# A change to a kernel

A Trainium2 kernel in raw Bass for eight cores. Each change is traced through the code before it is run; then its result is given, and at the end why.

## The inputs

The reference program's inputs, by name, type and shape, before any split over the cores:

~~~text
L0_attn_x: float32 [8, 256, 128]
L0_attn_Wq: float32 [16, 64, 128]
L0_attn_Wk: float32 [16, 64, 128]
L0_attn_Wv: float32 [16, 64, 128]
L0_attn_Wo: float32 [128, 1024]
L0_attn_bo: float32 [128]
L0_ffn_Wqkv: float32 [6, 128, 3072]
L0_ffn_q_scale: float32 [6, 64]
L0_ffn_k_scale: float32 [6, 64]
L0_ffn_Wo: float32 [6, 1024, 128]
L0_ffn_ln_g: float32 [6, 128]
L0_ffn_ln_b: float32 [6, 128]
L0_ffn_W1: float32 [6, 128, 682]
L0_ffn_b1: float32 [6, 682]
L0_ffn_W2: float32 [6, 341, 128]
L0_ffn_b2: float32 [6, 128]
L0_c: float32 [8, 128]
L0_wmod: float32 [128, 768]
L1_attn_Wq: float32 [128, 1024]
L1_attn_Wk: float32 [128, 1024]
L1_attn_Wv: float32 [128, 1024]
L1_attn_Wo: float32 [1024, 128]
L1_ffn_w_gate: float32 [352, 128]
L1_ffn_w_up: float32 [352, 128]
L1_ffn_w_down: float32 [128, 352]
L1_c: float32 [8, 128]
L1_wmod: float32 [128, 768]
~~~

## The kernel

This version passes the check below. Parts that the changes do not touch are left out, as marked.

~~~python
from contextlib import ExitStack
import numpy as np
import concourse.bass as bass
from concourse import mybir
ALU = mybir.AluOpType
ACT = mybir.ActivationFunctionType
AX = mybir.AxisListType
F32 = mybir.dt.float32
BF16 = mybir.dt.bfloat16
P = 128
NCORES = 8
S = 256
DH = 64
PAIRS = 8
INNER = PAIRS * P
# ... lines 16 to 22 left out
FIRST = 8
SC0 = float(np.float32(1.0) / np.float32(0.04))
FILL = 1.0e9
# ... lines 26 to 30 left out
HALF = S // 2
# ... lines 32 to 38 left out
        self.e, self.sem, self.base, self.n = e, sem, base, 0
# ... lines 40 to 43 left out
def build(nc, xT, cT, wmod, bo, w0, w1, wl, f1, f2, cols, tabs, mask, mats, wgu, wd, out):
    ctx = ExitStack()
    with ctx:
        def sb(name, shape, dt=F32):
# ... lines 48 to 50 left out
        X = sb("X", [P, S])
        R = sb("R", [P, S])
        H = sb("H", [P, S])
        WB = sb("WB", [P, 4 * INNER])
# ... lines 55 to 57 left out
        XS = sb("XS", [P, 2, 1 + S])
# ... lines 59 to 69 left out
        MOD = sb("MOD", [P, 2, 6])
        MT = sb("MT", [P, 2, 2])
        BO = sb("BO", [P, 1])
        KC = sb("KC", [P, 4])
        xc = sb("xc", [P, S])
        xq = sb("xq", [P, S])
# ... lines 76 to 87 left out
        qkT = sb("qkT", [P, PAIRS, 2, S])
        vb = sb("vb", [P, PAIRS, 2, P])
        mx = sb("mx", [P, 2, 16])
        bm = sb("bm", [P, 2, 16])
        LIM = sb("LIM", [P, 16])
        sm = sb("sm", [P, 2, 16])
        rq = sb("rq", [P, 4, 4])
        nb = sb("nb", [P, 2, 4])
        rs = sb("rs", [P, 2, 16])
# ... lines 97 to 105 left out
        s1 = share(0, 2, 1024)
        pe_ = share(2048, 2, 1024)
        pn = share(4096, 2, 1024)
        pt = lv_[:, :, :, :].rearrange("p l j d -> p (l j d)")[:, 0:8 * S].rearrange(
            "p (a h k n) -> p a h k n", a=2, h=2, k=2)
        ot = sb("ot", [P, 2, S])
# ... lines 112 to 124 left out
        PS = ctx.enter_context(nc.psum_tensor("PS", [P, 8, 512], F32))
# ... lines 126 to 138 left out
        s_cs = sem("s_cs")
# ... lines 140 to 184 left out
        g_qev = sem("g_qev")
        g_vev = sem("g_vev")
        g_sc = sem("g_sc")
        g_d = sem("g_d")
        g_mx = sem("g_mx")
        g_exp = sem("g_exp")
        g_w = sem("g_w")
        g_f = sem("g_f")
        g_dl = sem("g_dl")
        g_cp = sem("g_cp")
# ... lines 195 to 197 left out
        g_ptv = sem("g_ptv")
        g_av = sem("g_av")
        g_oev = sem("g_oev")
        g_wo = sem("g_wo")
        g_res = sem("g_res")
        l_res = sem("l_res")
        n_cen = sem("n_cen")
        n_sq = sem("n_sq")
        n_var = sem("n_var")
        n_ln = sem("n_ln")
        n_rs = sem("n_rs")
        n_xn = sem("n_xn")
        n_h = sem("n_h")
# ... lines 211 to 229 left out
        q_res = sem("q_res")
        COUNTERS = [g_av, g_d, g_exp, g_mx, g_oev, g_pn, g_pta, g_ptv, g_qev, g_qk, g_res, g_sc, g_tp,
# ... lines 232 to 237 stand in the diff
            for _ in range(times):
# ... lines 239 to 268 stand in the diff
            for j in range(2):
                chain(e.tensor_copy(MSKB[:, j, :].rearrange("p (u k) -> p u k", u=4),
                                    MSK[:, 1:2, 0:DH].broadcast_to([P, 4, DH])))
# ... lines 272 to 289 left out
        def rows_pe(e):
            e.wait_ge(n_diag, 1)
            for i in range(2):
                x = e.matmul(PS[:, 7, i * P:(i + 1) * P], MEAN, diag[:, i, :], start=True, stop=True)
            x.then_inc(n_row, 1)
        def rows_act(e):
# ... lines 296 to 322 stand in the diff
                i = e.matmul(PS[:, bank, j:j + 1], WM[:, k, j * P:(j + 1) * P], CE[:, k:k + 1],
                             start=True, stop=True)
            i.then_inc(s_m, 1)
        def mod_dve(e, chain, k, bank, a, b):
            chain(e.tensor_copy(MOD[:, k, a:b], PS[:, bank, a:b]))
            for j in range(a, b):
                g = MOD[:, k, j:j + 1]
                sg, ab = MT[:, 0:1, j // 3], MT[:, 1:2, j // 3]
                if j % 3 == 1:
                    chain(e.tensor_scalar(g, g, 1.0, None, ALU.add))
                if j % 3 == 2:
                    e.tensor_scalar(sg, g, 0.0, 2.0, ALU.is_ge, ALU.mult)
                    chain(e.scalar_tensor_tensor(out=ab, in0=g, scalar=-1.0, in1=g, op0=ALU.mult, op1=ALU.max))
# ... lines 336 to 342 stand in the diff
        WEIGHTS_STEPS = (0, 0, 0, 0, 2, 2, 2, 2, 5, 5, 4, 0, 0, 0, 0, 6)
        WEIGHTS_ABS, WEIGHTS_SIGN = (1, 7), (5, 13)
# ... lines 345 to 353 stand in the diff
        def place(n):
            l, r = divmod(n, 2 * QUADS)
            return l, r // QUADS, r % QUADS
        def rounds(order, after=()):
# ... lines 358 to 364 left out
        B_V, B_ITEM, B_WO, B_FFN = 3, (4, 5), 6, 7
        B_VALUES = B_V - 1, B_V
        def local_pe(e):
            before = dict(values=0, project_v=0, hidden=0)
            def project(n):
                l, j, g = place(n)
# ... lines 371 to 378 stand in the diff
                    e.wait_ge(s_t1, n - 1)
                x = XS[:, l % 2, j * HALF:(j + 1) * HALF]
# ... lines 381 to 385 left out
            def project_v(n):
                l, j, g = place(n)
                if g % 2 == 0:
# ... lines 389 to 391 left out
                    if before["hidden"]:
                        e.wait_ge(f_gu, 3 * before["hidden"])
                    if before["values"]:
                        e.wait_ge(s_oev, before["values"])
# ... lines 396 to 416 left out
            def scores(n):
# ... lines 418 to 431 left out
            def values(n):
                l, j, g = place(n)
                p = n % 2
                e.wait_ge(s_pt, n + 1)
# ... lines 436 to 441 stand in the diff
                before["values"] += 1
                blocks_ = [(j, b, b * DH + WIN, DH if b < 3 else WIN, b * WIN) for b in range(4)]
                if j:
                    blocks_.append((0, 3, 0, WIN, 0))
                for s, (k, b, a, w, o) in enumerate(blocks_):
                    d = b * 4 * DH + g * DH
                    for c, r, q in HEADS:
                        i = e.matmul(PS[r, B_VALUES[c], o:o + w], lv_[q, l % 2, k, d:d + DH], lpt[q, p, a:a + w],
                                     start=(s == 0), stop=(s == len(blocks_) - 1), skip_group_check=True)
                i.then_inc(s_av, 1)
            def project_out(n):
# ... lines 453 to 458 stand in the diff
                    w = 3 * INNER + (2 * g + c) * P
                    i = e.matmul(PS[:, B_WO, 0:HALF], WL[:, l % 2, w:w + P], ot[:, p, c * HALF:(c + 1) * HALF],
# ... lines 461 to 469 left out
            def variance(f):
                e.wait_ge(f_sq, f + 1)
                e.matmul(PS[:, B_FFN, HALF:2 * HALF], MEAN, c2[:, :], start=True, stop=True).then_inc(f_var, 1)
# ... lines 473 to 481 left out
            def hidden(f):
                l = f // 2
                e.wait_ge(s_vev, before["project_v"])
                if before["values"]:
                    e.wait_ge(s_oev, before["values"])
# ... lines 487 to 497 left out
                m.then_inc(f_y, 1)
# ... lines 499 to 511 stand in the diff
                if t % 2 == 0:
                    e.wait_ge(s_wb[t // 2], 32)
                c = HALVES[0]
# ... lines 515 to 517 left out
                e.matmul(PS[:, B_EARLY[t % 2], 2 * HALF:3 * HALF], H[:, c],
                         WB[:, 2 * INNER + t * P:2 * INNER + (t + 1) * P], start=True, stop=True).then_inc(s_early, 1)
# ... lines 520 to 527 left out
        def local_act(e):
            def squares(n):
# ... lines 530 to 533 left out
                e.activation(sq[:, p, :], PS[:, p, :], ACT.Square).then_inc(s_sq, 1)
            def evac_v(n):
                l, j, g = place(n)
                if g % 2 == 0:
# ... lines 538 to 541 left out
                    e.activation(v[:, :, g // 2 * P:(g // 2 + 1) * P],
                                 PS[:, B_V, :].rearrange("p (b m) -> p b m", b=4), ACT.Copy).then_inc(s_vev, 1)
# ... lines 544 to 570 left out
            def evac(n):
# ... lines 572 to 576 left out
                e.activation(ot[:, p, :].rearrange("p (c n) -> p c n", c=2), PS[:, a:b + 1, 0:HALF],
                             ACT.Copy).then_inc(s_oev, 1)
            def spread(f):
                e.wait_ge(f_cen, f + 1)
                e.activation(c2[:, :], PS[:, B_FFN, 0:HALF], ACT.Square).then_inc(f_sq, 1)
            def deviation(f):
                e.wait_ge(f_var, f + 1)
                e.activation(rstd[:, :], PS[:, B_FFN, HALF:2 * HALF], ACT.Ln, bias=KC[:, 2:3]).then_inc(f_ln, 1)
# ... lines 585 to 588 left out
            def gates(f):
# ... lines 590 to 593 left out
                for i, (o, w) in enumerate(FCH):
                    b = l * NV + C_B1G + i
                    e.activation(ga[0:w, i, :], PS[0:w, B_FFN, i * HALF:(i + 1) * HALF], ACT.Gelu,
# ... lines 597 to 605 stand in the diff
                             PS[:, B_EARLY[t % 2], 0:2 * HALF].rearrange("p (i n) -> p i n", i=2), ACT.Copy)
                e.activation(vb[:, t, 0, :], PS[:, B_EARLY[t % 2], 2 * HALF:3 * HALF], ACT.Copy).then_inc(s_eev, 1)
# ... lines 608 to 620 left out
        def local_dve(e):
# ... lines 622 to 627 left out
            def rotary(n):
# ... lines 629 to 634 left out
                e.tensor_tensor(t1[:, p, :].rearrange("p (i c n) -> p i c n", i=2, c=2),
                                PS[:, p, :].rearrange("p (i c n) -> p i c n", i=2, c=2), table,
                                ALU.mult).then_inc(s_t1, 1)
# ... lines 638 to 649 left out
            def maxima(n):
                p = n % 2
                e.wait_ge(s_sc, n + 1)
                top = PS[:, B_ITEM[n % 2], 4 * DH:4 * DH + 4]
# ... lines 654 to 664 left out
            def turn(n):
# ... lines 666 to 679 left out
            def normed(f):
# ... lines 681 to 683 left out
                e.scalar_tensor_tensor(out=scaled, in0=PS[:, B_FFN, 0:HALF],
                                       scalar=CO[:, l * NV + C_G:l * NV + C_G + 1], in1=rstd[:, :],
                                       op0=ALU.mult, op1=ALU.mult).then_inc(f_n, 1)
                e.wait_ge(f_n, f + 1)
                e.tensor_scalar(hl[:, :], scaled, CO[:, l * NV + C_B:l * NV + C_B + 1], None,
                                ALU.add).then_inc(f_h, 1)
            def gated(f):
                l = f // 2
                e.wait_ge(f_a, f + 1)
                for i, (o, w) in enumerate(FCH):
# ... lines 694 to 697 left out
                    e.scalar_tensor_tensor(out=hg[0:w, i, :], in0=PS[0:w, B_V, i * HALF:(i + 1) * HALF],
                                           scalar=CO[0:w, b:b + 1], in1=ga[0:w, i, :],
                                           op0=ALU.add, op1=ALU.mult).then_inc(f_gu, 1)
# ... lines 701 to 710 left out
            def join(n):
                e.wait_ge(f_out, 2 * DEPTH - 1 + n)
                c = HALVES[n]
# ... lines 714 to 720 stand in the diff
                    e.wait_ge(s_sc, ITEMS)
# ... lines 722 to 731 left out
        def rotary_table(e, l, i):
# ... lines 733 to 735 left out
            e.tensor_scalar(LT[:, l % 2, i, :], TAB[:, i, :], CO[:, c:c + 1], None, ALU.mult).then_inc(s_lt, 1)
        def local_pool(e):
# ... lines 738 to 740 left out
            def rotated(n):
# ... lines 742 to 748 left out
                e.tensor_tensor(x, x, table, ALU.mult).then_inc(s_t2, 1)
            def add(n):
# ... lines 751 to 755 left out
                e.tensor_tensor(qk[:, p, :], t1[:, p, :], rt[:, p, :], ALU.add).then_inc(s_add, 1)
            def divide(n):
# ... lines 758 to 761 left out
                e.tensor_tensor(pn[:, p, 0:256].rearrange("p (g k) -> p g k", g=4),
                                pe_[:, p, 0:256].rearrange("p (g k) -> p g k", g=4),
                                rs[:, p, 0:4].unsqueeze(2).broadcast_to([P, 4, DH]), ALU.mult).then_inc(s_pn, 1)
# ... lines 765 to 771 left out
        def score_bank(k, n, j):
            return 1 + (2 * n + j) % 3 if k else 2 + j
        def new_values(k):
            return PS[:, 0, S:S + P] if k else PS[:, 1, 0:S]
# ... lines 776 to 783 stand in the diff
                    e.wait_ge(s_wb[t // 2], (k + 1) * 16)
                e.wait_ge(g_qev, FIRST + n)
# ... lines 786 to 788 left out
                e.matmul(PS[:, 0, c], WB[:, t * P:(t + 1) * P], H[:, c], start=True, stop=True)
# ... lines 790 to 797 stand in the diff
                if k:
                    e.wait_ge(g_qev, FIRST + n)
                for j in range(k, 2):
                    i = e.matmul(new_values(k)[:, (j - k) * P:(j - k + 1) * P], H[:, j * P:(j + 1) * P],
                                 WB[:, 2 * INNER + t * P:2 * INNER + (t + 1) * P],
# ... lines 803 to 820 stand in the diff
                e.wait_ge(g_pta, FIRST + n)
# ... lines 822 to 866 stand in the diff
                else:
# ... lines 868 to 879 stand in the diff
                             ACT.Copy).then_inc(g_vev, 1)
            def exps(t, n):
                p = t % 2
                e.wait_ge(g_d if k else g_mx, FIRST + (2 * n + 2 if k else n + 1))
# ... lines 884 to 897 stand in the diff
            def evac_pt(t, n):
# ... lines 899 to 914 stand in the diff
                    e.activation(MOD[:, 1, :], PS[:, 0, 0:6], ACT.Copy).then_inc(s_m, 1)
                if s in WEIGHTS_ABS:
                    quant_act(e, WEIGHTS_ABS.index(s))
# ... lines 918 to 948 stand in the diff
                    e.wait_ge(g_mx, FIRST + n + 1)
# ... lines 950 to 956 stand in the diff
            def weights(t, n):
                p = t % 2
# ... lines 959 to 965 stand in the diff
                                      AX.X, ALU.add))
                chain(e.tensor_tensor_scan(ls[:, p, :], al[:, p, :], sm[:, p, :], 0.0, ALU.mult, ALU.add))
                e.reciprocal(wt[:, p, :], ls[:, p, :]).then_inc(g_w, 1)
                assert chain.n == WGHT[k], chain.n
            def evac_pt(t, n):
                p = t % 2
                if k and t < PAIRS - BY_VECTOR:
# ... lines 973 to 980 stand in the diff
                    e.wait_ge(g_f, FIRST + n - before + 1)
                    e.wait_ge(g_tp, FIRST + n - 1)
                    e.tensor_tensor(pn[:, p, :].rearrange("p (g q) -> p g q", g=16),
# ... lines 984 to 1008 stand in the diff
                    chain(e.tensor_tensor(u[:, :, 0:3], w[:, :, 0:3], a[:, :, 1:4], ALU.mult))
                    for i in (2, 1, 0):
                        j = e.tensor_tensor(w[:, :, i:i + 1], u[:, :, i:i + 1], w[:, :, i + 1:i + 2], ALU.mult)
# ... lines 1012 to 1014 left out
                    e.wait_ge(g_f, FIRST + n - before + 1)
# ... lines 1016 to 1019 left out
                e.tensor_tensor(v[0], v[1], f, ALU.mult).then_inc(g_pn, 1)
            def steps_down(t, n):
                p = t % 2
                e.wait_ge(g_mx, FIRST + n + 1)
                m = mx[:, p, :].rearrange("p (g k) -> p g k", k=4)
                e.tensor_tensor(dl[:, p, :].rearrange("p (g k) -> p g k", k=4)[:, :, 1:4],
                                m[:, :, 0:3], m[:, :, 1:4], ALU.subtract).then_inc(g_dl, 1)
            def besides(s):
# ... lines 1028 to 1031 left out
                    masks_pool(e)
                if s in WEIGHTS_SIGN:
# ... lines 1034 to 1040 stand in the diff
                return WG[:, n, :, :].rearrange("p k n -> p (k n)")
            return (WD, tok[:, 0:P], tok[:, P:S], hid[:, 0, :], hid[:, 1, :])[n - 3][:, :]
# ... lines 1043 to 1055 left out
        def quant_pool(e, n):
# ... lines 1057 to 1060 left out
            e.tensor_tensor(x, x, half, ALU.mult).then_inc(q_sp, 1)
        def quant(e, n, k):
# ... lines 1063 to 1065 left out
            done, before = q_op[p], n // 2 * (OPS - 2)
            if k == 0:
                e.wait_ge(q_abs, n + 1)
                e.tensor_reduce(scale, blocks(mag, n), AX.X, ALU.max).then_inc(done, 1)
            if k == 1:
                e.wait_ge(done, before + 1)
                e.tensor_scalar(scale, scale, 1.0 / 6.0, 1e-12, ALU.mult, ALU.max).then_inc(done, 1)
            if k == 2:
                e.wait_ge(done, before + 2)
                e.tensor_scalar(half, scale, 0.5, None, ALU.mult).then_inc(q_sc, 1)
            if k == 3:
                e.reciprocal(inverse, scale).then_inc(done, 1)
            if k == 4:
                e.wait_ge(done, before + 3)
# ... lines 1080 to 1093 left out
            if k == 13:
                e.wait_ge(done, before + 12)
                e.wait_ge(q_sp, n + 1)
                e.tensor_tensor(job(n), c, sgn[:, p, 0:w], ALU.mult).then_inc(q_q, 1)
        def fp4_pe(e):
# ... lines 1099 to 1107 left out
            for j, c in enumerate(HALVES):
                e.wait_ge(q_q, TOKENS + j + 1)
                e.transpose(PS[:, 7, c], tok[:, c], IDN).then_inc(q_t, 1)
# ... lines 1111 to 1119 left out
            for j in range(2):
# ... lines 1121 to 1128 left out
                for i, (o, w) in enumerate(QCH):
                    x = e.matmul(PS[:, 6 + j, 0:P], WDT[0:w, i, :], h3[0:w, i, j * P:(j + 1) * P],
                                 start=(i == 0), stop=(i == 2))
# ... lines 1132 to 1138 stand in the diff
            e.preload_act_table_set("silu_and_others")
            e.wait_ge(q_t, 1)
            e.activation(WGT[:, :, :], PS[:, 4:6, 0:QI], ACT.Copy).then_inc(q_wt, 1)
# ... lines 1142 to 1144 left out
            e.activation(WDT[0:w, 2, :], PS[0:w, 6, 2 * P:3 * P], ACT.Copy).then_inc(q_wt, 1)
            for j, c in enumerate(HALVES):
                e.wait_ge(q_t, 3 + j)
                e.activation(hT[:, c], PS[:, 7, c], ACT.Copy).then_inc(q_wt, 1)
# ... lines 1149 to 1154 left out
            for j in range(2):
# ... lines 1156 to 1158 left out
                e.activation(h3[0:w, 2, j * P:(j + 1) * P], PS[0:w, j, 2 * P:3 * P], ACT.Copy).then_inc(q_ev, 1)
# ... lines 1160 to 1162 left out
        def fp4_dve(e):
            def multiply(j):
                e.wait_ge(q_gu, 2 * j + 2)
                e.wait_ge(q_silu, j + 1)
                e.tensor_tensor(hid[:, j, :], PS[:, 4 + j, 0:QI], act_[:, j, :], ALU.mult).then_inc(q_mul, 1)
# ... lines 1168 to 1179 left out
            for j, c in enumerate(HALVES):
                e.wait_ge(q_y, j + 1)
                e.scalar_tensor_tensor(out=X[:, c], in0=PS[:, 6 + j, 0:P], scalar=MOD[:, 1, 5:6], in1=X[:, c],
                                       op0=ALU.mult, op1=ALU.add).then_inc(q_res, 1)
        block = ctx.enter_context(nc.Block())
        @block.sync
        def _(e):
            e.dma_start(X[:, :], xT).then_inc(s_x, 16)
# ... lines 1188 to 1212 left out
            e.dma_start(MSK[:, :], mask).then_inc(s_co, 16)
            e.dma_start(WM[:, 1, :], wmod[1]).then_inc(s_wm[1], 16)
# ... lines 1215 to 1221 stand in the diff
                e.wait_ge(s_wo, (l - 1) * 2 * QUADS)
                layer_weights(l)
                e.wait_ge(f_y, (l - 1) * 2)
                ffn_weights(l)
            for j, c in enumerate(HALVES):
                e.wait_ge(q_res, j + 1)
                e.dma_start(out[:, c], X[:, c]).then_inc(s_out, 16)
            e.wait_ge(s_out, 32)
        @block.tensor
        def _(e):
# ... lines 1232 to 1238 left out
            e.wait_ge(s_m, 1)
            mod_pe(e, 0, (0, 1), 2)
# ... lines 1241 to 1256 stand in the diff
            tokens_pe(e)
            fp4_pe(e)
        @block.scalar
        def _(e):
            e.preload_act_table_set("natural_log_exp_and_others")
            e.wait_ge(s_ct, 16)
            e.activation(CE[:, :], CT[:, :], ACT.Exp, scale=-1.0).then_inc(s_c, 1)
            e.wait_ge(s_kc, 1)
# ... lines 1265 to 1275 stand in the diff
            fp4_act(e)
# ... lines 1277 to 1293 left out
        def _(e):
# ... lines 1295 to 1302 left out
            e.tensor_tensor(CE[:, :], CT[:, :], CR[:, :], ALU.mult).then_inc(s_m, 1)
# ... lines 1304 to 1308 left out
            e.wait_ge(s_bo, 16)
# ... lines 1310 to 1319 stand in the diff
def _tables():
    half = np.arange(0, DH, 2, dtype=np.float32)
    inv = (np.float32(1.0) / np.float32(10000.0) ** (half / np.float32(DH))).astype(np.float32)
    tok = np.arange(S, dtype=np.float32)
    freq = np.concatenate([tok[:, None] * inv[None, :]] * 2, -1)
    base = ((half + np.float32(0.4 * DH)) / np.float32(1.4 * DH)).astype(np.float32)
# ... lines 1326 to 1384 left out
~~~

## The check

Each version is built for the chip and then run in the instruction-level simulator with its race detector on. The run must end, and the outputs must be finite and agree with the reference within bounds. A version can fail by a data race, a semaphore race, a deadlock, NaN or inf, wrong values, a read of memory that it has not written, or a refusal by the build. The simulator fills memory that was never written with NaN and refuses most reads of bytes that still belong to an earlier tile. The race detector takes semaphore waits and drains, with what follows from them, as order. Queue order serves between TensorE's matmuls and transposes, except in the row-tile case below; on another engine it does not order a compute instruction's write after an earlier compute instruction's read, whatever the distance. It also counts as data races, when nothing orders them, two engines on one PSUM bank and 32-partition quadrant, reads included; two matmuls from different row tiles of one tiling mode into one bank and quadrant; and two Pool instructions in which different Q7 cores both read or both write the same 16 partitions, the cores being counted from each operand's start partition. A wait on an engine's compute instruction covers its earlier compute instructions. Most reads of SBUF or PSUM bytes last written under another tensor's name are refused, padding included.

## Change 1, to the kernel above

~~~diff
--- before.py
+++ after.py
@@ -232,6 +232,9 @@
                     g_vev, g_vp, g_w, g_wo, g_f]
         MEAN, CENTRE, ONES, IDN, HEADS2 = (MAT[:, i, :] for i in range(5))
         B_LN = 1
+        FOR_LAYERS, FOR_BLOCK = (1, 2), (3, 4)
+        def ln_bank(call):
+            return {1: 3, 2: 2}.get(call, B_LN)
         B_EARLY = 0, 4
         HALVES = slice(0, HALF), slice(HALF, S)
         def keep_warm(e, bank, times):
@@ -239,30 +242,32 @@
                 e.matmul(PS[:, bank, 0:P], idle[:, :], idle[:, :], start=True, stop=True)
         def ln_centre(e, call, ready, count, c=slice(0, S)):
             e.wait_ge(ready, count)
-            e.matmul(PS[:, B_LN, c], CENTRE, X[:, c], start=True, stop=True).then_inc(n_cen, 1)
+            e.matmul(PS[:, ln_bank(call), c], CENTRE, X[:, c], start=True, stop=True).then_inc(n_cen, 1)
         def ln_variance(e, call, c=slice(0, S)):
             e.wait_ge(n_sq, call + 1)
-            e.matmul(PS[:, B_LN, S + c.start:S + c.stop], MEAN, xq[:, c], start=True, stop=True).then_inc(n_var, 1)
+            e.matmul(PS[:, ln_bank(call), S + c.start:S + c.stop], MEAN, xq[:, c],
+                     start=True, stop=True).then_inc(n_var, 1)
         def ln_square(e, call, c=slice(0, S)):
             e.wait_ge(n_cen, call + 1)
-            e.activation(xq[:, c], PS[:, B_LN, c], ACT.Square).then_inc(n_sq, 1)
+            e.activation(xq[:, c], PS[:, ln_bank(call), c], ACT.Square).then_inc(n_sq, 1)
         def ln_deviation(e, call, c=slice(0, S)):
             e.wait_ge(n_var, call + 1)
-            e.activation(xq[:, c], PS[:, B_LN, S + c.start:S + c.stop], ACT.Ln, bias=KC[:, 2:3]).then_inc(n_ln, 1)
+            e.activation(xq[:, c], PS[:, ln_bank(call), S + c.start:S + c.stop], ACT.Ln,
+                         bias=KC[:, 2:3]).then_inc(n_ln, 1)
             e.wait_ge(n_ln, call + 1)
             e.activation(xq[:, c], xq[:, c], ACT.Exp, scale=-0.5).then_inc(n_rs, 1)
         def ln_apply(e, call, k, scale, offset, c=slice(0, S)):
             g, o = MOD[:, k, scale:scale + 1], MOD[:, k, offset:offset + 1]
             e.wait_ge(n_rs, call + 1)
-            e.scalar_tensor_tensor(out=xc[:, c], in0=PS[:, B_LN, c], scalar=g, in1=xq[:, c],
+            e.scalar_tensor_tensor(out=xc[:, c], in0=PS[:, ln_bank(call), c], scalar=g, in1=xq[:, c],
                                    op0=ALU.mult, op1=ALU.mult).then_inc(n_xn, 1)
             e.wait_ge(n_xn, call + 1)
-            if call != 1:
+            if call not in FOR_LAYERS:
                 e.tensor_scalar(H[:, c], xc[:, c], o, None, ALU.add).then_inc(n_h, 1)
             else:
                 for h in range(2):
                     r = slice(h * DH, (h + 1) * DH)
-                    i = e.tensor_scalar(XS[r, 0, h:h + S], xc[r, :], o[r, :], None, ALU.add)
+                    i = e.tensor_scalar(XS[r, 0, c.start + h:c.stop + h], xc[r, c], o[r, :], None, ALU.add)
                 i.then_inc(n_h, 1)
         def masks_pool(e):
             chain = Chain(e, s_band, 0)
@@ -296,27 +301,27 @@
             e.wait_ge(n_row, 1)
             e.activation(rows[:, :, :], PS[:, 7, 0:2 * P].rearrange("p (i n) -> p i n", i=2), ACT.Copy)
         def tokens_pe(e):
-            e.wait_ge(g_res, FIRST + 2)
+            e.wait_ge(g_res, FIRST + 3)
             for c in HALVES:
                 i = e.matmul(PS[:, B_LN, c], X[:, c], CENTRE, start=True, stop=True)
             i.then_inc(n_cen, 1)
         def tokens_act(e):
-            e.wait_ge(n_cen, 5)
+            e.wait_ge(n_cen, 6)
             for j, c in enumerate(HALVES):
                 i = e.activation(xq[:, c], PS[:, B_LN, c], ACT.Square, accum_out=dev[:, j:j + 1])
             i.then_inc(n_sq, 1)
-            e.wait_ge(n_sq, 5)
+            e.wait_ge(n_sq, 6)
             e.activation(dev[:, :], dev[:, :], ACT.Ln, bias=KC[:, 2:3], scale=1.0 / P).then_inc(n_ln, 1)
-            e.wait_ge(n_ln, 5)
+            e.wait_ge(n_ln, 6)
             e.activation(dev[:, :], dev[:, :], ACT.Exp, scale=-0.5).then_inc(n_rs, 1)
         def tokens_dve(e):
-            e.wait_ge(n_rs, 5)
+            e.wait_ge(n_rs, 6)
             for j, c in enumerate(HALVES):
                 i = e.scalar_tensor_tensor(out=xc[:, c], in0=PS[:, B_LN, c], scalar=dev[:, j:j + 1], in1=rows[:, 0, :],
                                            op0=ALU.mult, op1=ALU.mult)
                 i.then_inc(n_xn, 1)
             for j, c in enumerate(HALVES):
-                e.wait_ge(n_xn, 5 + j)
+                e.wait_ge(n_xn, 6 + j)
                 e.tensor_tensor(tok[:, c], xc[:, c], rows[:, 1, :], ALU.add).then_inc(n_h, 1)
         def mod_pe(e, k, columns, bank):
             for j in columns:
@@ -336,7 +341,17 @@
                     e.tensor_scalar(sg, sg, -1.0, None, ALU.add)
                     chain(e.tensor_scalar(ab, ab, 0.25, None, ALU.max))
                     chain(e.tensor_tensor(g, sg, ab, ALU.mult))
-        NS, LAST = PAIRS, 12
+        NS, LAST = (PAIRS + 1, PAIRS), 12
+        def pair(t):
+            return min(t, PAIRS - 1)
+        def queries(k, t):
+            return HALVES[t - PAIRS + 1] if k == 0 and t >= PAIRS - 1 else slice(0, S)
+        def scored(t):
+            return PAIRS if t >= PAIRS - 1 else t
+        def by_query(k, t, x):
+            x = x.rearrange("p (h j n) -> p h j n", h=2, j=2)
+            c = queries(k, t)
+            return x[:, :, c.start // HALF:c.stop // HALF, :]
         HEADS = [(i // 2, slice(i % 2 * DH, (i % 2 + 1) * DH), slice(i * WIN, (i + 1) * WIN)) for i in range(4)]
         BY_VECTOR = 2
         OPS, BEHIND = 14, 8
@@ -345,9 +360,10 @@
         TABLES, MASKS, MODULATION = (1, 2, 3, 4), 6, 10
         ZEROED = 7
         def steps(e, base, stages, beside=None):
-            for s in range(NS + LAST):
+            items = NS[1 if base else 0]
+            for s in range(items + LAST):
                 for stage, lag in stages:
-                    if 0 <= s - lag < NS:
+                    if 0 <= s - lag < items:
                         stage(s - lag, base + s - lag)
                 if beside is not None:
                     beside(s)
@@ -371,8 +387,8 @@
                 if g == 0:
                     if j == 0:
                         e.wait_ge(s_wl[l % 2], 16 * (l // 2 + 1))
-                    if n == 0:
-                        e.wait_ge(n_h, 2)
+                    if l == 0:
+                        e.wait_ge(n_h, 2 + j)
                     if l:
                         e.wait_ge(f_out, 2 * (l - 1) + j + 1)
                 if n >= 2:
@@ -436,6 +452,8 @@
                 e.wait_ge(s_vev, n // 2 + 1)
                 if n:
                     e.wait_ge(s_oev, n)
+                else:
+                    e.wait_ge(n_h, 3)
                 e.wait_ge(s_vev, before["project_v"])
                 if before["hidden"]:
                     e.wait_ge(f_gu, 3 * before["hidden"])
@@ -453,6 +471,8 @@
                 l, j, g = place(n)
                 p = n % 2
                 e.wait_ge(s_oev, n + 1)
+                if n == 0:
+                    e.wait_ge(n_h, 3)
                 if g == 0 and n:
                     e.wait_ge(f_mid, n // QUADS)
                 for c in range(2):
@@ -499,13 +519,13 @@
             def half_centre(n):
                 e.wait_ge(s_t1, ITEMS)
                 keep_warm(e, 0, 20)
-                ln_centre(e, 2, l_res, 1, HALVES[0])
+                ln_centre(e, FOR_BLOCK[0], l_res, 1, HALVES[0])
             def half_variance(n):
                 keep_warm(e, 0, 18)
-                ln_variance(e, 2, HALVES[0])
+                ln_variance(e, FOR_BLOCK[0], HALVES[0])
             def early(t):
                 if t == 0:
-                    e.wait_ge(n_h, 3)
+                    e.wait_ge(n_h, 4)
                     e.wait_ge(s_exp, ITEMS)
                 if t >= 2:
                     e.wait_ge(s_eev, t - 1)
@@ -597,9 +617,9 @@
                                  bias=CO[0:w, b:b + 1]).then_inc(f_ge, 1)
                 e.preload_act_table_set("natural_log_exp_and_others")
             def half_square(n):
-                ln_square(e, 2, HALVES[0])
+                ln_square(e, FOR_BLOCK[0], HALVES[0])
             def half_deviation(n):
-                ln_deviation(e, 2, HALVES[0])
+                ln_deviation(e, FOR_BLOCK[0], HALVES[0])
             def evac_early(t):
                 e.wait_ge(s_early, t + 1)
                 e.activation(qkT[:, t, :, 0:HALF],
@@ -714,7 +734,7 @@
                 e.scalar_tensor_tensor(out=X[:, c], in0=R[:, c], scalar=MOD[:, 0, 5:6], in1=X[:, c],
                                        op0=ALU.mult, op1=ALU.add).then_inc(l_res, 1)
             def half_apply(n):
-                ln_apply(e, 2, 1, 1, 0, HALVES[0])
+                ln_apply(e, FOR_BLOCK[0], 1, 1, 0, HALVES[0])
             def quantize(n):
                 if n == 0:
                     e.wait_ge(s_ssq, ITEMS)
@@ -776,8 +796,11 @@
         def block_pe(e, k):
             new = slice(k * HALF, S)
             def project(t, n):
+                if t == PAIRS:
+                    return
+                n = k * PAIRS + t
                 if t == 0:
-                    e.wait_ge(n_h, 3 * k + 1)
+                    e.wait_ge(n_h, 4 * k + 1)
                     if k:
                         e.wait_ge(s_eev, PAIRS)
                 if t % 2 == 0:
@@ -790,8 +813,11 @@
                 e.matmul(PS[:, 0, S + c.start:2 * S], WB[:, INNER + t * P:INNER + (t + 1) * P], H[:, c],
                          start=True, stop=True).then_inc(g_qk, 1)
             def project_v(t, n):
+                if t == PAIRS:
+                    return
+                n = k * PAIRS + t
                 if t == 0:
-                    e.wait_ge(n_h, 3 * k + 1)
+                    e.wait_ge(n_h, 4 * k + 1)
                 if t % 2 == 0:
                     e.wait_ge(s_wb[t // 2], (k + 1) * 16)
                 e.wait_ge(g_vev, FIRST + n)
@@ -803,18 +829,19 @@
                                  start=True, stop=True)
                 i.then_inc(g_vp, 1)
             def scores(t, n):
-                p = t % 2
+                if t == PAIRS:
+                    return
                 if n == 0:
                     e.wait_ge(s_pz, ZEROED)
-                e.wait_ge(g_qev, FIRST + n + 1)
+                e.wait_ge(g_qev, FIRST + k * PAIRS + t + 1)
                 e.wait_ge(g_d, FIRST + 2 * n - k)
                 for j in range(2):
                     for h in range(2):
                         r = slice(h * DH, (h + 1) * DH)
-                        i = e.matmul(PS[:, score_bank(k, n, h), j * S:(j + 1) * S], qkT[r, t, 0, j * P:(j + 1) * P],
+                        i = e.matmul(PS[:, score_bank(k, t, h), j * S:(j + 1) * S], qkT[r, t, 0, j * P:(j + 1) * P],
                                      qkT[r, t, 1, :], start=True, stop=True)
                         if j:
-                            i.then_inc(g_sc, 1)
+                            i.then_inc(g_sc, 2 if k == 0 and t == PAIRS - 1 else 1)
             def turn(t, n):
                 p = t % 2
                 e.wait_ge(g_pn, FIRST + n + 1)
@@ -822,45 +849,51 @@
                 e.wait_ge(g_ptv, FIRST + n)
                 for h in range(2):
                     for kt in range(2):
-                        for j in range(2):
-                            o = kt * S + j * P
-                            c = (2 * h + j) * S + kt * P
-                            i = e.transpose(PS[:, 4 + h, o:o + P], pn[:, p, c:c + P], IDN)
+                        for a in range(queries(k, t).start, queries(k, t).stop, P):
+                            c = (2 * h + a // P) * S + kt * P
+                            i = e.transpose(PS[:, 4 + h, kt * S + a:kt * S + a + P], pn[:, p, c:c + P], IDN)
                 i.then_inc(g_tp, 1)
             def values(t, n):
                 p = t % 2
                 e.wait_ge(g_pta, FIRST + n + 1)
                 e.wait_ge(g_ptv, FIRST + n + 1)
                 e.wait_ge(g_oev, FIRST + n)
+                c = queries(k, t)
                 for h in range(2):
                     for kt in range(2):
-                        i = e.matmul(PS[h * DH:(h + 1) * DH, 6, 0:S],
-                                     vb[:, t, kt, h * DH:(h + 1) * DH], pt[:, p, h, kt, :],
+                        i = e.matmul(PS[h * DH:(h + 1) * DH, 6, c],
+                                     vb[:, pair(t), kt, h * DH:(h + 1) * DH], pt[:, p, h, kt, c],
                                      start=(kt == 0), stop=(kt == 1), skip_group_check=True)
                 i.then_inc(g_av, 1)
             def project_out(t, n):
                 p = t % 2
                 e.wait_ge(g_oev, FIRST + n + 1)
                 if t == 0:
-                    e.wait_ge(g_res, FIRST + k)
-                i = e.matmul(PS[:, 7, 0:S], WB[:, 3 * INNER + t * P:3 * INNER + (t + 1) * P],
-                             ot[:, p, :], start=(t == 0), stop=(t == NS - 1))
+                    e.wait_ge(g_res, FIRST + 2 * k)
+                if t == PAIRS:
+                    e.wait_ge(g_res, FIRST + 1)
+                c = queries(k, t)
+                i = e.matmul(PS[:, 7, c], WB[:, 3 * INNER + pair(t) * P:3 * INNER + (pair(t) + 1) * P],
+                             ot[:, p, c], start=(t == 0), stop=(t == NS[k] - 1), skip_group_check=True)
                 i.then_inc(g_wo, 1)
             def fill(s):
                 if k == 0 and s == 8:
                     e.wait_ge(s_wm[1], 16)
-                    e.wait_ge(g_qev, FIRST + NS)
+                    e.wait_ge(g_qev, FIRST + PAIRS)
                     mod_pe(e, 1, range(6), 0)
-            order = ([(scores, 1), (project, 0), (project_v, 0), (project_out, 6), (values, 4), (turn, 3)],
-                     [(scores, 1), (project_v, 0), (project, 0), (project_out, 7), (values, 5), (turn, 4)])[k]
-            steps(e, k * NS, order, fill)
+            order = ([(scores, 1), (project, 0), (project_v, 0), (project_out, 5), (turn, 3), (values, 4)],
+                     [(scores, 1), (project_v, 0), (project, 0), (project_out, 6), (turn, 4), (values, 5)])[k]
+            steps(e, k * NS[0], order, fill)
         def block_act(e, k):
             new = slice(k * HALF, S)
             def evac_qk(t, n):
+                if t == PAIRS:
+                    return
+                n = k * PAIRS + t
                 e.wait_ge(g_qk, FIRST + n + 1)
                 if k:
                     e.wait_ge(g_vp, FIRST + n + 1)
-                    e.wait_ge(g_sc, FIRST + 2 * (n - PAIRS + 1))
+                    e.wait_ge(g_sc, FIRST + 2 * (t + 1))
                 if k:
                     e.activation(qkT[:, t, :, new], PS[:, 0, :].rearrange("p (i n) -> p i n", i=2)[:, :, new],
                                  ACT.Copy).then_inc(g_qev, 1)
@@ -868,12 +901,21 @@
                     e.activation(qkT[:, t, 0, :], PS[:, 0, 0:S], ACT.Copy, scale=1.0 / FILL)
                     e.activation(qkT[:, t, 1, :], PS[:, 0, S:2 * S], ACT.Copy).then_inc(g_qev, 1)
             def copy_scores(t, n):
-                e.wait_ge(g_sc, FIRST + 2 * n + 1)
+                e.wait_ge(g_sc, FIRST + 2 * scored(t) + 1)
                 e.wait_ge(g_exp, FIRST + n - 1)
-                e.activation(s1[:, t % 2, 0:2 * S], PS[:, 2, :], ACT.Copy).then_inc(g_cp, 1)
+                if t == PAIRS:
+                    e.wait_ge(g_d, FIRST + 2 * n - 1)
+                c = queries(k, t)
+                e.activation(s1[:, t % 2, 0:2 * S].rearrange("p (j n) -> p j n", j=2)[:, c.start // HALF:c.stop // HALF, :],
+                             PS[:, 2, :].rearrange("p (j n) -> p j n", j=2)[:, c.start // HALF:c.stop // HALF, :],
+                             ACT.Copy).then_inc(g_cp, 1)
             def evac_v(t, n):
+                if t == PAIRS:
+                    return
+                n = k * PAIRS + t
                 e.wait_ge(g_vp, FIRST + n + 1)
-                e.wait_ge(g_av, FIRST + n - 7)
+                if k:
+                    e.wait_ge(g_av, FIRST + (t + 1 if t < PAIRS - 1 else NS[0]))
                 if k:
                     e.wait_ge(g_qk, FIRST + n + 1)
                 e.activation(vb[:, t, k:, :], new_values(k).rearrange("p (j d) -> p j d", d=P),
@@ -884,14 +926,15 @@
                 e.wait_ge(g_pn, FIRST + n - 1)
                 e.wait_ge(g_w, FIRST + n - 1)
                 if k == 0:
-                    for g in range(4):
+                    c = queries(k, t)
+                    for g in [2 * h + j for h in range(2) for j in range(c.start // HALF, c.stop // HALF)]:
                         i = e.activation(pe_[:, p, g * S:(g + 1) * S], s1[:, p, g * S:(g + 1) * S],
                                          ACT.Exp, bias=nb[:, p, g:g + 1], scale=-SC0 * FILL,
                                          accum_out=sm[:, p, g:g + 1])
                     i.then_inc(g_exp, 1)
                 else:
                     a, d = (v[:, p, :].rearrange("p (g k) -> p g k", k=4)[:, :, 1:4] for v in (al, dl))
-                    e.wait_ge(g_dl, n - PAIRS + 1)
+                    e.wait_ge(g_dl, t + 1)
                     e.activation(a, d, ACT.Exp, scale=DH ** -0.5)
                     e.activation(pe_[:, p, :], s1[:, p, :], ACT.Exp,
                                  scale=DH ** -0.5).then_inc(g_exp, 1)
@@ -899,16 +942,18 @@
                 p = t % 2
                 e.wait_ge(g_tp, FIRST + n + 1)
                 e.wait_ge(g_av, FIRST + n - 1)
-                e.activation(pt[:, p, 0, :, :].rearrange("p a n -> p (a n)"), PS[:, 4, :],
+                c = queries(k, t)
+                e.activation(pt[:, p, 0, :, c], PS[:, 4, :].rearrange("p (a n) -> p a n", a=2)[:, :, c],
                              ACT.Copy).then_inc(g_pta, 1)
                 if k and t < PAIRS - BY_VECTOR:
-                    e.activation(pt[:, p, 1, :, :].rearrange("p a n -> p (a n)"), PS[:, 5, :],
+                    e.activation(pt[:, p, 1, :, c], PS[:, 5, :].rearrange("p (a n) -> p a n", a=2)[:, :, c],
                                  ACT.Copy).then_inc(g_ptv, 1)
             def evac_o(t, n):
                 p = t % 2
                 e.wait_ge(g_av, FIRST + n + 1)
                 e.wait_ge(g_wo, FIRST + n - 1)
-                e.activation(ot[:, p, :], PS[:, 6, 0:S], ACT.Copy).then_inc(g_oev, 1)
+                c = queries(k, t)
+                e.activation(ot[:, p, c], PS[:, 6, c], ACT.Copy).then_inc(g_oev, 1)
             def besides(s):
                 if s == MODULATION:
                     e.wait_ge(s_m, 4)
@@ -918,31 +963,31 @@
                     quant_sign(e, WEIGHTS_ABS.index(s))
             order = ([(evac_v, 1), (copy_scores, 1), (evac_pt, 4), (evac_qk, 0), (exps, 2), (evac_o, 4)],
                      [(evac_qk, 0), (evac_v, 0), (evac_o, 5), (evac_pt, 4), (exps, 1)])[k]
-            steps(e, k * NS, order, besides if k == 0 else None)
+            steps(e, k * NS[0], order, besides if k == 0 else None)
         def block_dve(e, k):
             SOFT, WGHT = (2, 1), (0, 2)
-            before = k * NS
+            before = k * NS[0]
             def soft(t, n):
                 p = t % 2
                 chain = Chain(e, s_cs, before * SOFT[0] + (n - before) * SOFT[k])
                 e.wait_ge(g_exp, FIRST + n - 1)
                 if k == 0:
-                    s1v = s1[:, p, :].rearrange("p (j n) -> p j n", j=2)
-                    e.wait_ge(g_sc, FIRST + 2 * n + 2)
-                    chain(e.tensor_scalar(s1v[:, 1, :], PS[:, 3, :], 0.0, None, ALU.is_equal))
+                    x, bank = (by_query(k, t, v) for v in (s1[:, p, :], PS[:, 2:4, :].rearrange("p h n -> p (h n)")))
+                    top = by_query(k, t, mx[:, p, 0:4])
+                    e.wait_ge(g_sc, FIRST + 2 * scored(t) + 2)
+                    chain(e.tensor_scalar(x[:, 1], bank[:, 1], 0.0, None, ALU.is_equal))
                     e.wait_ge(g_cp, n + 1)
-                    e.scalar_tensor_tensor(out=s1v[:, 0, :], in0=PS[:, 2, :], scalar=0.0, in1=s1v[:, 0, :],
+                    e.scalar_tensor_tensor(out=x[:, 0], in0=bank[:, 0], scalar=0.0, in1=x[:, 0],
                                            op0=ALU.is_equal, op1=ALU.subtract).then_inc(g_d, 1)
-                    e.tensor_tensor(s1v[:, 1, :], s1v[:, 1, :], PS[:, 3, :], ALU.subtract).then_inc(g_d, 1)
+                    e.tensor_tensor(x[:, 1], x[:, 1], bank[:, 1], ALU.subtract).then_inc(g_d, 1)
                     e.wait_ge(g_d, FIRST + 2 * n + 2)
-                    chain(e.tensor_reduce(mx[:, p, 0:4], s1[:, p, :].rearrange("p (g q) -> p g q", g=4),
-                                          AX.X, ALU.min))
-                    e.tensor_scalar(nb[:, p, :], mx[:, p, 0:4], SC0 * FILL, None, ALU.mult).then_inc(g_mx, 1)
+                    chain(e.tensor_reduce(top, x, AX.X, ALU.min))
+                    e.tensor_scalar(by_query(k, t, nb[:, p, :]), top, SC0 * FILL, None, ALU.mult).then_inc(g_mx, 1)
                 else:
                     for j in range(2):
                         e.wait_ge(g_sc, FIRST + 2 * n + j + 1)
                         i = e.tensor_reduce(bm[:, p, 8 * j:8 * j + 8],
-                                            PS[:, score_bank(k, n, j), :].rearrange("p (g q) -> p g q", g=8),
+                                            PS[:, score_bank(k, t, j), :].rearrange("p (g q) -> p g q", g=8),
                                             AX.X, ALU.max)
                     chain(i)
                     e.tensor_tensor_scan(mx[:, p, :], LIM[:, :], bm[:, p, :], 0.0, ALU.min, ALU.max).then_inc(g_mx, 1)
@@ -950,7 +995,7 @@
                     for j in range(2):
                         e.tensor_tensor(
                             s1[:, p, j * 512:(j + 1) * 512].rearrange("p (g q) -> p g q", g=8),
-                            PS[:, score_bank(k, n, j), :].rearrange("p (g q) -> p g q", g=8),
+                            PS[:, score_bank(k, t, j), :].rearrange("p (g q) -> p g q", g=8),
                             mx[:, p, 8 * j:8 * j + 8].rearrange("p (g o) -> p g o", o=1)
                             .broadcast_to([P, 8, 64]), ALU.subtract).then_inc(g_d, 1)
                 assert chain.n == SOFT[k]
@@ -959,7 +1004,7 @@
                 e.wait_ge(g_exp, FIRST + n + 1)
                 e.wait_ge(g_pn, FIRST + n - 1)
                 if k == 0:
-                    e.reciprocal(rs[:, p, 0:4], sm[:, p, 0:4]).then_inc(g_w, 1)
+                    e.reciprocal(by_query(k, t, rs[:, p, 0:4]), by_query(k, t, sm[:, p, 0:4])).then_inc(g_w, 1)
                     return
                 chain = Chain(e, s_cw, (n - before) * WGHT[k])
                 chain(e.tensor_reduce(sm[:, p, :], pe_[:, p, :].rearrange("p (g q) -> p g q", g=16),
@@ -973,8 +1018,9 @@
                     return
                 e.wait_ge(g_tp, FIRST + n + 1)
                 e.wait_ge(g_av, FIRST + n - 1)
-                e.tensor_copy(pt[:, p, 1, :, :].rearrange("p a n -> p (a n)"),
-                              PS[:, 5, :]).then_inc(g_ptv, 1)
+                c = queries(k, t)
+                e.tensor_copy(pt[:, p, 1, :, c],
+                              PS[:, 5, :].rearrange("p (a n) -> p a n", a=2)[:, :, c]).then_inc(g_ptv, 1)
             def divide(t, n):
                 if t >= PAIRS - BY_VECTOR:
                     p = t % 2
@@ -984,25 +1030,27 @@
                                     pe_[:, p, :].rearrange("p (g q) -> p g q", g=16),
                                     wt[:, p, :].unsqueeze(2).broadcast_to([P, 16, 64]), ALU.mult).then_inc(g_pn, 1)
             def residual(t, n):
-                if t == NS - 1:
+                if t >= PAIRS - 1:
+                    c = queries(k, t)
                     e.wait_ge(g_wo, FIRST + n + 1)
-                    e.scalar_tensor_tensor(out=X[:, :], in0=PS[:, 7, 0:S], scalar=MOD[:, k, 2:3], in1=X[:, :],
+                    e.scalar_tensor_tensor(out=X[:, c], in0=PS[:, 7, c], scalar=MOD[:, k, 2:3], in1=X[:, c],
                                            op0=ALU.mult, op1=ALU.add).then_inc(g_res, 1)
             def quantize(s):
                 for o in range(sum(WEIGHTS_STEPS[:s]), sum(WEIGHTS_STEPS[:s + 1])):
                     quant(e, o // OPS, o % OPS)
-            order = ([(residual, 7), (evac_pt, 3), (soft, 0), (weights, 1)],
+            order = ([(residual, 6), (evac_pt, 3), (soft, 0), (weights, 1)],
                      [(divide, 3), (residual, 5), (soft, 0), (evac_pt, 4), (weights, 1)])[k]
-            steps(e, k * NS, order, quantize if k == 0 else None)
+            steps(e, k * NS[0], order, quantize if k == 0 else None)
         def block_pool(e, k):
-            before = k * NS
+            before = k * NS[0]
             def divide(t, n):
                 p = t % 2
                 e.wait_ge(g_w, FIRST + n + 1)
                 e.wait_ge(g_tp, FIRST + n - 1)
                 if k == 0:
-                    v = [a[:, p, :].rearrange("p (g q) -> p g q", g=4) for a in (pn, pe_)]
-                    f = rs[:, p, 0:4].rearrange("p (g o) -> p g o", o=1).broadcast_to([P, 4, S])
+                    v = [by_query(k, t, a[:, p, :]) for a in (pn, pe_)]
+                    f = by_query(k, t, rs[:, p, 0:4])
+                    f = f.broadcast_to(v[0].shape)
                 else:
                     chain = Chain(e, s_cp, (n - before) * 3)
                     w, a, u = (v[:, p, :].rearrange("p (g k) -> p g k", k=4) for v in (wt, al, rs))
@@ -1034,7 +1082,7 @@
                     quant_pool(e, WEIGHTS_SIGN.index(s))
             order = ([(divide, 0)],
                      [(steps_down, 1), (divide, 2)])[k]
-            steps(e, k * NS, order, besides if k == 0 else None)
+            steps(e, k * NS[0], order, besides if k == 0 else None)
         TOKENS, HIDDEN = 4, 6
         def job(n):
             if n < 3:
@@ -1132,7 +1180,7 @@
                 x.then_inc(q_y, 1)
         def fp4_act(e):
             for j in range(2):
-                e.wait_ge(n_h, 5 + j)
+                e.wait_ge(n_h, 6 + j)
                 quant_act(e, TOKENS + j)
             for j in range(2):
                 quant_sign(e, TOKENS + j)
@@ -1215,7 +1263,7 @@
             for l in range(2):
                 layer_weights(l)
                 ffn_weights(l)
-            e.wait_ge(g_wo, FIRST + NS)
+            e.wait_ge(g_wo, FIRST + NS[0])
             for i in range(QUADS):
                 block_weights(w1, i)
             for l in range(2, DEPTH):
@@ -1241,16 +1289,16 @@
             mod_pe(e, 0, (2, 3, 4, 5), 7)
             e.wait_ge(s_mat[1], 16)
             block_pe(e, 0)
-            keep_warm(e, 0, 12)
-            ln_centre(e, 1, g_res, FIRST + 1)
-            keep_warm(e, 0, 12)
-            ln_variance(e, 1)
-            keep_warm(e, 0, 22)
+            for j, call in enumerate(FOR_LAYERS):
+                keep_warm(e, 0, 8)
+                ln_centre(e, call, g_res, FIRST + 1 + j, HALVES[j])
+                keep_warm(e, 0, 8)
+                ln_variance(e, call, HALVES[j])
             local_pe(e)
             keep_warm(e, 5, 20)
-            ln_centre(e, 3, l_res, 2, HALVES[1])
+            ln_centre(e, FOR_BLOCK[1], l_res, 2, HALVES[1])
             keep_warm(e, 5, 8)
-            ln_variance(e, 3, HALVES[1])
+            ln_variance(e, FOR_BLOCK[1], HALVES[1])
             rows_pe(e)
             keep_warm(e, 5, 20)
             block_pe(e, 1)
@@ -1265,11 +1313,12 @@
             ln_square(e, 0)
             ln_deviation(e, 0)
             block_act(e, 0)
-            ln_square(e, 1)
-            ln_deviation(e, 1)
+            for j, call in enumerate(FOR_LAYERS):
+                ln_square(e, call, HALVES[j])
+                ln_deviation(e, call, HALVES[j])
             local_act(e)
-            ln_square(e, 3, HALVES[1])
-            ln_deviation(e, 3, HALVES[1])
+            ln_square(e, FOR_BLOCK[1], HALVES[1])
+            ln_deviation(e, FOR_BLOCK[1], HALVES[1])
             rows_act(e)
             block_act(e, 1)
             tokens_act(e)
@@ -1310,10 +1359,11 @@
             chain(e.tensor_tensor(BO[:, :], BO[:, :], MOD[:, 0, 2:3], ALU.mult))
             chain(e.tensor_scalar(X[:, :], X[:, :], BO[:, :], None, ALU.add))
             block_dve(e, 0)
-            ln_apply(e, 1, 0, 4, 3)
+            for j, call in enumerate(FOR_LAYERS):
+                ln_apply(e, call, 0, 4, 3, HALVES[j])
             local_dve(e)
             rows_dve(e)
-            ln_apply(e, 3, 1, 1, 0, HALVES[1])
+            ln_apply(e, FOR_BLOCK[1], 1, 1, 0, HALVES[1])
             block_dve(e, 1)
             tokens_dve(e)
             fp4_dve(e)
~~~

### Trace

1. Diff in order.
 - `ln_bank`: calls 1 and 2 use PSUM banks 3 and 2, others bank 1. `ln_*` take it; the XS write is per half.
 - `tokens_*` counts rise by one (`g_res` 3, `n_*` 6).
 - `NS=(9,8)`, `pair`, `queries`, `scored`, `by_query`; `steps` picks its item count from base.
 - Local PE: waits on `n_h` 2+j and 3; half calls become 3 and 4; `early` waits `n_h` 4.
 - `block_pe`: pair-counted stages return at t=8; `g_sc` +2 at t=7; per-half turn, values, project_out; order changed.
 - `block_act`, `block_dve`, `block_pool`: per-half operands on s1, pe_, pn, sm, rs, nb, mx, pt, ot, X.
 - fp4 waits, sync wait on `g_wo`, and the main sequences follow.

2. LayerNorm counts. Calls 0 to 4 each add one to `n_cen`, `n_sq`, `n_var`, `n_ln`, `n_rs`, `n_xn`, `n_h`. Tokens wait 6 on `n_cen`, `n_sq`, `n_ln` and `n_rs`: the sixth increment. Their STTs take `n_xn` to 6 and 7, matching `6 + j`; `n_h` reaches 6 and 7, matching fp4. Block 1 waits `4 * k + 1` = 5, call 4; `early` waits 4, call 3. Counts agree.

3. Pair counts. `g_qk`, `g_qev`, `g_vp`, `g_vev` get 8 per block, with `n = k * PAIRS + t`. Block 1 t=0 scores wait `g_qev` FIRST+9: its own evacuation. For `g_sc`, t=0..6 give 14, and t=7 gives 16 then 18. `scored(7)=scored(8)=8`, so the waits are 17 and 18, both met only when both heads are written. Block 1 t=0 waits 19 and 20: right. The old test `2 * (t + 1)` = 16 at t=7 in block 1 evac_qk could pass before the last block 0 matmul, but `g_qk` FIRST+16 there comes from a later PE matmul, and TensorE matmuls complete in order.

4. Item counts. `g_d` is 18 after block 0; block 1 scores wait `2n-1` = 17, 19, 21. Banks are 1,2 / 3,1 / 2,3, so slot 2t+1 reuses slot 2t-2's bank, and 2t-1 finished slots cover it. Bank 1 at t=0 was last read by `ln_apply` call 4; project(0), earlier on PE, waited `n_h` 5. Chain `s_cs`: 2×9=18, and block 1 starts at `before * 2` = 18. `g_dl` waits t+1, and `g_f` waits n-9+1 = t+1. `g_wo` is 9 then 17; sync waits 9 before reloading WB.

5. Does slot parity break between blocks, since t=8 and block 1's t=0 both use slot 0? evac_o at n=9 waits only `g_wo` FIRST+8, while project_out(8) reads ot slot 0. It also waits `g_av` FIRST+10, a PE instruction after project_out(8). The s1 case: soft at n=9 waits `g_exp` FIRST+8, yet its `g_sc` wait follows, on PE, values(8), which needed exps(8). Both are ordered.

6. The split item. t=7: `queries` = 0:128, groups 0 and 2; t=8: 128:256, groups 1 and 3. copy_scores(8) reads bank 2 columns 256:512 into s1 group 1. Could it read bank 2 while DVE reads it for item 7? It waits `g_d` FIRST+15, the increment on item 7's STT, the only DVE read of bank 2 there. Item 8's STT waits `g_cp` 9. Bank 3 is read by DVE alone. exps writes sm 1 and 3; the reciprocal reads those; Pool's divide writes pn groups 1 and 3. turn(8) reads `(2h+1)*256 + kt*128` and writes `kt*256+128`; evac_pt and values use the same columns. No unwritten column is read.

7. Bank 7. project_out(0) starts with all 256 columns, clearing and setting the bits. t=7 adds to 0:128, t=8 to 128:256 using `pair(8)` = 7. Neither starts a group, so no sum is lost. Residual(7) reads bank 7 after `g_wo` 8, and project_out(8) waits `g_res` FIRST+1. The Trainium skill's PSUM page allows a synchronised read inside an accumulation group, and the collision rule is met by that wait. Block 1 waits FIRST+2.

8. Deadlock in the new order? At PE step s: scores(s-1), project(s), project_v(s), project_out(s-5), turn(s-3), values(s-4). Early, s=3: turn(0) needs Pool divide(0), from weights(0) at DVE step 1 and exps(0) at ACT step 2. s=8: turn(5) needs evac_pt(4): ACT step 8 and DVE step 7, each needing turn(4) at PE step 7; ACT reaches it past copy_scores(7), needing scores(7), already issued. values(4) follows with evac_o(3) from ACT step 7. s=13: project_out(8) needs residual(7) at DVE step 13, which needs project_out(7) from PE step 12. No cycle.

9. After block 0. Call 1 writes bank 3 after `g_res` FIRST+1; DVE's residual(7), step 13, follows soft(8), step 8, which had waited on ACT's last bank 2 copy. Keep-warm on bank 0: ACT's modulation read at step 10 precedes evac_o(8), awaited by project_out(8). Call 2 writes bank 2 while DVE may read bank 3: different banks. Call 1 reads X[:,0:128] while residual(8) writes 128:256: disjoint.

10. XS. Call 1 writes columns h:h+128, call 2 128+h:256+h. Project j=0 reads 0:128, which call 2 never writes, after `n_h` 2; j=1 reads 128:256 after `n_h` 3. Is bank 3 safe for local project_v? Call 1's reader ended before `n_h` 2. Values write banks 2 and 3 and wait `n_h` 3 at n=0. The bodies between project_v and values are partly left out; no printed early access touches bank 2. pt lies in the local value buffer; values(8) precedes every local matmul on PE.

11. Same-engine rewrites of xc: call 3 rewrites half 0, read for `n_h` 2, and call 4 half 1, read for `n_h` 3; PE waited on both, and `n_rs` follows from PE. xq halves are ordered the same way through `n_cen`.

12. Legality. by_query gives `[P,2,1 or 2,256]`, three free dims; PSUM inputs stay at one per DVE instruction, and Pool sees only SBUF. Reduce writes `[P,2,j,1]`: element counts match, though a builder might want the last dimension dropped. `then_inc(g_sc, 2)` on a matmul is new; the skill's overview says compute semaphores increment by 1, while no printed builder rule refuses 2. Neither becomes a fault from the printed lines, but both leave doubt.

13. Weighing. The riskiest new access is copy_scores(8) on bank 2 beside DVE's item 7; the `g_d` FIRST+15 wait closes it. The bank 7 half read is closed by `g_res` FIRST+1. The remaining doubt is a build refusal over the increment of 2 or the reduce shape. The forecast is that the version runs clean.

Verdict before the run: it passes the check (chance of passing: 77 in 100).

### Result

The version passed the check.

## Why change 1 passed

A near version failed with a data race:

~~~text
PsumBankConflict: PSUM bank conflict (core 0): DVE WRITE(PS) and the earlier PE WRITE(PS) both use PSUM bank 6, partitions 0-31, and nothing orders them: the earlier instruction is PE instruction #94 and engine DVE is only synchronized with PE instructions through #82.
Prior Instruction I-268 :  PE Matmult out=[dt.float32@PS_set+3072:[[4096, 64], [1, 256]]] in=[dt.float32@lv_set+256:[[4096, 128], [1, 256]], dt.float32@vb_set+128:[[2048, 128], [1, 64]]] start_tensor_calc=False stop_tensor_calc=True tile_size=(128, 64) tile_position=(0, 0) 
[cut]
~~~

From that version to this one (the hunks that bear on the fault; 8 others are left out):

~~~diff
--- before.py
+++ after.py
@@ -966,6 +974,6 @@
                 if k == 0:
                     x, bank = (by_query(k, t, v) for v in (s1[:, p, :], PS[:, 2:4, :].rearrange("p h n -> p (h n)")))
-                    top = by_query(k, t, PS[:, 6, S + 4 * p:S + 4 * p + 4])
-                    e.wait_ge(g_sc, FIRST + 2 * n + 2)
+                    top = by_query(k, t, mx[:, p, 0:4])
+                    e.wait_ge(g_sc, FIRST + 2 * scored(t) + 2)
                     chain(e.tensor_scalar(x[:, 1], bank[:, 1], 0.0, None, ALU.is_equal))
                     e.wait_ge(g_cp, n + 1)
~~~

The place that most easily breaks is where `soft` keeps the score minima. This version has `top = by_query(k, t, mx[:, p, 0:4])`, so `tensor_reduce(top, x, AX.X, ALU.min)` writes SBUF. The printed block 0 lines then leave bank 6 to PE and ACT: `values` waits `g_oev` FIRST + n before writing, and `evac_o` waits `g_av` FIRST + n + 1 before reading.

The near version had `top = by_query(k, t, PS[:, 6, S + 4 * p:S + 4 * p + 4])`. Its message names a DVE write and PE matmul #94 in bank 6, partitions 0-31. The matmul writes 256 columns from element 3072, which is 6 × 512, and reads `vb_set+128`: `values(0)`, h = 0, kt = 1. The DVE writer is not named, but among the printed DVE lines only the reduction, whose output is `top`, writes bank 6. The minima sat from column 256 on, the matmul in columns 0 to 255. Disjoint columns do not help: the stated check and the Trainium skill's PSUM page both go by bank and quadrant. DVE was synchronised with PE only through #82, because the waits in `soft` that it had passed by then, on scores, copies and exponentials, cover only PE instructions before `values(0)`; the DVE's `evac_pt` does wait on `g_av`, but it covers `values(0)` only from its third item on. The other printed difference, `scored(t)` in the `g_sc` wait, changes the count only at t = 7 (16 against 18), so it has no part in a conflict with `values(0)`.

The kernel before the change also reduced into `mx`. Two other new risks are held by `g_d` FIRST + 15 in `copy_scores(8)` and by `g_res` FIRST + 1 before `project_out(8)`.

The trace in hindsight. The forecast was right. Steps 6, 7 and 8 carried most of the pass: the recounts give `g_d` 2 × 8 - 1 = 15, `g_wo` 8 before residual(7), and project_out(8) and residual(7) both at step 13, after project_out(7) at step 12. The trace never recorded that the minima stay in SBUF, the point on which the near version failed, and it gave bank 6 no check of its own. Step 10 rested partly on left-out local bodies. The result settles step 12's doubts for build and simulator: `then_inc(g_sc, 2 ...)` and the reduction's output shape are accepted. The check shows nothing of either on a chip.

To carry over. When a change splits an item and rewrites the operands of a vector step, check which memory each result lands in, and for any PSUM bank it names, whether waits or drains, on either side, order it with every other engine's access to the same bank and quadrant, even in disjoint columns.
